# A change to a kernel

A Trainium2 kernel in raw Bass. Each change is traced through the code before it is run; then its result is given, and at the end why.

## The reference

~~~python
import numpy as np
import jax
import jax.numpy as jnp
def _softmax(x, axis=-1):
    return jax.nn.softmax(x, axis=axis)
def _gelu(x):
    return jax.nn.gelu(x, approximate=True)
def _silu(x):
    return jax.nn.silu(x)
def _sigmoid(x):
    return jax.nn.sigmoid(x)
def _layernorm(x, axis=-1, eps=1e-05):
    m = jnp.mean(x, axis=axis, keepdims=True)
    v = jnp.var(x, axis=axis, keepdims=True)
    return (x - m) / jnp.sqrt(v + eps)
def _scatter_add(tgt, idx, src, axis=0):
    return tgt.at[idx].add(src)
def _segment_sum(src, seg, n):
    return jax.ops.segment_sum(src, seg, n)
kernel_name = 'mk_macaron_d1_jaxref_r8_adf06d'
def setup_inputs(seed: int=0):
    np.random.seed(seed)
    _w = jnp.asarray
    def _L0_attn_setup():
        import jax, jax.numpy as jnp
        import numpy as np
        HIDDEN = 256
        NUM_HEADS = 16
        NUM_KV_HEADS = 4
        HEAD_DIM = 128
        ROPE_BASE = 10000.0
        def apply_rope(x):
            B, H, S, D = x.shape
            half = D // 2
            inv_freq = 1.0 / ROPE_BASE ** (jnp.arange(half, dtype=jnp.float32) / half)
            ang = jnp.arange(S, dtype=jnp.float32)[:, None] * inv_freq[None, :]
            cos = jnp.cos(ang).astype(x.dtype)
            sin = jnp.sin(ang).astype(x.dtype)
            x1, x2 = (x[..., :half], x[..., half:])
            return jnp.concatenate([x1 * cos - x2 * sin, x1 * sin + x2 * cos], axis=-1)
        key = jax.random.key(seed)
        ks = jax.random.split(key, 6)
        B, S = (2, 256)
        sd = 1.0 / np.sqrt(HIDDEN)
        x = jax.random.normal(ks[0], (B, S, HIDDEN), dtype=jnp.float32)
        wq = jax.random.normal(ks[1], (NUM_HEADS * HEAD_DIM, HIDDEN), dtype=jnp.float32) * sd
        wk = jax.random.normal(ks[2], (NUM_KV_HEADS * HEAD_DIM, HIDDEN), dtype=jnp.float32) * sd
        wv = jax.random.normal(ks[3], (NUM_KV_HEADS * HEAD_DIM, HIDDEN), dtype=jnp.float32) * sd
        wo = jax.random.normal(ks[4], (HIDDEN, NUM_HEADS * HEAD_DIM), dtype=jnp.float32) * sd
        key_weights = jnp.ones((NUM_HEADS,), dtype=jnp.float32)
        return {'x': x, 'wq': wq, 'wk': wk, 'wv': wv, 'wo': wo, 'key_weights': key_weights}
    _L0_attn_in = _L0_attn_setup()
    def _L0_ffn_setup():
        import jax, jax.numpy as jnp
        import numpy as np
        TOP_K = 2
        EPS = 1e-06
        key = jax.random.key(seed)
        ks = jax.random.split(key, 5)
        B, S, D, E = (4, 256, 256, 8)
        sd = 1.0 / np.sqrt(D)
        return {'x': jax.random.normal(ks[0], (B, S, D), jnp.float32), 'router_w': jax.random.normal(ks[1], (D, E), jnp.float32) * sd, 'router_b': jnp.zeros((E,), jnp.float32), 'expert_w': jax.random.normal(ks[2], (E, D, D), jnp.float32) * sd, 'expert_b': jnp.zeros((E, D), jnp.float32), 'proj_w': jax.random.normal(ks[3], (D, D), jnp.float32) * sd, 'proj_b': jnp.zeros((D,), jnp.float32), 'norm_w': jnp.ones((D,), jnp.float32)}
    _L0_ffn_in = _L0_ffn_setup()
    _d = {'L0_attn_x': _L0_attn_in['x'], 'L0_attn_wq': _L0_attn_in['wq'], 'L0_attn_wk': _L0_attn_in['wk'], 'L0_attn_wv': _L0_attn_in['wv'], 'L0_attn_wo': _L0_attn_in['wo'], 'L0_attn_key_weights': _L0_attn_in['key_weights'], 'L0_ffn_router_w': _L0_ffn_in['router_w'], 'L0_ffn_router_b': _L0_ffn_in['router_b'], 'L0_ffn_expert_w': _L0_ffn_in['expert_w'], 'L0_ffn_expert_b': _L0_ffn_in['expert_b'], 'L0_ffn_proj_w': _L0_ffn_in['proj_w'], 'L0_ffn_proj_b': _L0_ffn_in['proj_b'], 'L0_ffn_norm_w': _L0_ffn_in['norm_w']}
    _x0 = _d['L0_attn_x']
    _d['L0_attn_x'] = jax.random.normal(jax.random.fold_in(jax.random.key(seed), 1), (4, 512, 256), dtype=_x0.dtype)
    del _x0
    return _d
def reference(L0_attn_x, L0_attn_wq, L0_attn_wk, L0_attn_wv, L0_attn_wo, L0_attn_key_weights, L0_ffn_router_w, L0_ffn_router_b, L0_ffn_expert_w, L0_ffn_expert_b, L0_ffn_proj_w, L0_ffn_proj_b, L0_ffn_norm_w):
    def _L0_attn_ref(x, wq, wk, wv, wo, key_weights):
        import jax, jax.numpy as jnp
        import numpy as np
        HIDDEN = 256
        NUM_HEADS = 16
        NUM_KV_HEADS = 4
        HEAD_DIM = 128
        ROPE_BASE = 10000.0
        def apply_rope(x):
            B, H, S, D = x.shape
            half = D // 2
            inv_freq = 1.0 / ROPE_BASE ** (jnp.arange(half, dtype=jnp.float32) / half)
            ang = jnp.arange(S, dtype=jnp.float32)[:, None] * inv_freq[None, :]
            cos = jnp.cos(ang).astype(x.dtype)
            sin = jnp.sin(ang).astype(x.dtype)
            x1, x2 = (x[..., :half], x[..., half:])
            return jnp.concatenate([x1 * cos - x2 * sin, x1 * sin + x2 * cos], axis=-1)
        B, S, _ = x.shape
        g = NUM_HEADS // NUM_KV_HEADS
        scale = HEAD_DIM ** (-0.5)
        q = (x @ wq.T).reshape(B, S, NUM_HEADS, HEAD_DIM).transpose(0, 2, 1, 3)
        k = (x @ wk.T).reshape(B, S, NUM_KV_HEADS, HEAD_DIM).transpose(0, 2, 1, 3)
        v = (x @ wv.T).reshape(B, S, NUM_KV_HEADS, HEAD_DIM).transpose(0, 2, 1, 3)
        q = apply_rope(q)
        k = apply_rope(k)
        k = jnp.repeat(k, g, axis=1)
        v = jnp.repeat(v, g, axis=1)
        k = k * key_weights[None, :, None, None]
        scores = jnp.einsum('bhqd,bhkd->bhqk', q, k) * scale
        causal = jnp.triu(jnp.ones((S, S), dtype=bool), k=1)
        scores = jnp.where(causal, -jnp.inf, scores)
        attn = jax.nn.softmax(scores, axis=-1)
        out = jnp.einsum('bhqk,bhkd->bhqd', attn, v)
        out = out.transpose(0, 2, 1, 3).reshape(B, S, NUM_HEADS * HEAD_DIM)
        return out @ wo.T
    def _L0_ffn_ref(x, router_w, router_b, expert_w, expert_b, proj_w, proj_b, norm_w):
        import jax, jax.numpy as jnp
        import numpy as np
        TOP_K = 2
        EPS = 1e-06
        B, S, D = x.shape
        E = router_b.shape[0]
        logits = jnp.einsum('bsd,de->bse', x, router_w) + router_b
        topk_vals, topk_idx = jax.lax.top_k(logits, TOP_K)
        topk_w = jax.nn.softmax(topk_vals, axis=-1)
        full_w = jnp.sum(jax.nn.one_hot(topk_idx, E, dtype=x.dtype) * topk_w[..., None], axis=-2)
        xf = x.reshape(-1, D)
        h = jnp.einsum('td,edf->etf', xf, expert_w) + expert_b[:, None, :]
        expert_out = jax.nn.silu(h)
        combined = jnp.einsum('etf,te->tf', expert_out, full_w.reshape(-1, E)).reshape(B, S, D)
        out = jnp.einsum('bsd,df->bsf', combined, proj_w) + proj_b
        y = x + out
        rms = jnp.sqrt(jnp.mean(y * y, axis=-1, keepdims=True) + EPS)
        return norm_w * (y / rms)
    x = L0_attn_x
    x = x + 0.5 * _L0_ffn_ref(_layernorm(x, axis=-1), L0_ffn_router_w, L0_ffn_router_b, L0_ffn_expert_w, L0_ffn_expert_b, L0_ffn_proj_w, L0_ffn_proj_b, L0_ffn_norm_w)
    x = x + _L0_attn_ref(_layernorm(x, axis=-1), L0_attn_wq, L0_attn_wk, L0_attn_wv, L0_attn_wo, L0_attn_key_weights)
    x = x + 0.5 * _L0_ffn_ref(_layernorm(x, axis=-1), L0_ffn_router_w, L0_ffn_router_b, L0_ffn_expert_w, L0_ffn_expert_b, L0_ffn_proj_w, L0_ffn_proj_b, L0_ffn_norm_w)
    return x
_drawn_inputs = setup_inputs
def setup_inputs(seed=0):
    import zlib
    import numpy as np
    out = dict(_drawn_inputs(seed))
    spreads = {'L0_attn_key_weights': (1.0, 0.2),
     'L0_ffn_router_b': (0.0, 0.1),
     'L0_ffn_expert_b': (0.0, 0.271),
     'L0_ffn_proj_b': (0.0, 0.1),
     'L0_ffn_norm_w': (1.0, 0.2)}
    factors = {}
    for name, (base, spread) in spreads.items():
        noise = np.random.default_rng([zlib.crc32(name.encode()), seed]).standard_normal(out[name].shape)
        drawn = base * np.exp(spread * noise) if base else spread * noise
        out[name] = jnp.asarray(drawn.astype(out[name].dtype))
    for name, factor in factors.items():
        out[name] = (out[name] * factor).astype(out[name].dtype)
    return out
~~~

## The kernel

This version passes the check below. Parts that the changes do not touch are left out, as marked.

~~~python
from contextlib import ExitStack
import numpy as np
import concourse.bass as bass
from concourse import mybir
F32 = mybir.dt.float32
F32R = mybir.dt.float32r
U32 = mybir.dt.uint32
ALU = mybir.AluOpType
ACT = mybir.ActivationFunctionType
P = 128
D = 256
C = D // P
BATCH, SEQ = 4, 512
# ... lines 14 to 16 left out
HEADS, KV, HD = 16, 4, 128
G = HEADS // KV
# ... lines 19 to 23 left out
GW = C * QKV + G * D
COLS = C * E + C * D + E * C
ROWS = 2 * D + 2 * E + HEADS
# ... lines 27 to 34 left out
def ffn_phase(nc, tag, d, shared, step_sems, passed, first, split, out):
    x, ident, z, zh, zl, e_raw, wa_hi, wa_lo, cosT, sinT, ga, gb, gc, vT = shared
    raw_done, vt_done, wb_in, swap_in = step_sems
    with ExitStack() as ctx:
# ... lines 39 to 52 left out
        rows = sb("rows", [P, ROWS])
# ... lines 54 to 103 left out
        RING = len(ex_ps)
# ... lines 105 to 111 left out
        LAST = BATCH - 1
# ... lines 113 to 117 left out
        def _(sp):
# ... lines 119 to 135 left out
            for e in range(E):
                if first:
                    sp.dma_start(e_raw[:, e, :], d["expert_w"][e]).then_inc(e_in[e], 16)
                if e == 1:
                    sp.dma_start(rows[:], d["rows"].partition_broadcast(P)).then_inc(rows_in, 16)
# ... lines 141 to 174 left out
        def _(pool):
# ... lines 176 to 183 left out
            def residual(j):
                if first or not (isinstance(j, int) and j == 0):
                    pool.wait_ge(z_done, BT * (j - J0) + BT)
                pool.tensor_tensor(zres[:, bass.ds((j % 2) * BT, BT), :], z[:],
                                   p_bias.unsqueeze(1).to_broadcast([P, BT, D]), ALU.add).then_inc(zres_done, 1)
# ... lines 189 to 198 left out
            def add_rows(i):
                pool.wait_ge(xn_done, BT * i + BT)
                xb = x[:, bass.ds(i * BT, BT), :]
                pool.tensor_tensor(xb, xb, y[:], ALU.add).then_inc(x_done, 1)
            def body(i, prev, more):
# ... lines 204 to 209 left out
                for j, e in enumerate(SUMS if more else SUMS[:2]):
                    for f in range(C):
# ... lines 212 to 218 left out
                        pool.tensor_tensor(acc[:, f, :], acc[:, f, :], u_ring[n % 4][:], ALU.add).then_inc(acc_done, 1)
# ... lines 220 to 223 left out
                if not more:
                    for f in range(C):
                        e3, e4 = (u_ring[(C * e + f) % 4] for e in (3, 4))
                        pool.wait_ge(mult_done, MULT0 + C * E * i + C * 4 + f + 1)
                        pool.tensor_tensor(e4[:], e4[:], e3[:], ALU.add).then_inc(acc_done, 1)
                    for f in range(C):
# ... lines 230 to 232 left out
                        pool.tensor_tensor(e4[:], e4[:], last5[:, f, :], ALU.add).then_inc(acc_done, 1)
# ... lines 234 to 248 left out
        def _(dve):
            dve.sem_inc(mult_done, MULT0)
            def norm_stats(j):
# ... lines 252 to 260 left out
                dve.tensor_scalar(ve[:], mv[:, :, 1], LN_EPS, None, ALU.add).then_inc(ln_var, 1)
            def norm_rows(j):
# ... lines 263 to 268 left out
                for t in range(BT):
                    dve.tensor_scalar(z[:, t, :], x[:, bass.ds(b * BT + t, 1), :], mv[:, t, 0:1], rs[:, t:t + 1],
                                      ALU.subtract, ALU.mult).then_inc(z_done, 1)
            def z_rest(j):
                for c in range(C):
                    dve.wait_ge(zhi_done, C * (j - J0) + c + 1)
                    to = bass.ds(block_of(j) * SEQ, SEQ)
                    dve.tensor_tensor(zl[:, c, to], t_ps[c][:], zh[:, c, to].bitcast(F32), ALU.subtract).then_inc(zlo_done, 1)
            def gating(j):
# ... lines 278 to 280 left out
                dve.tensor_tensor(l0[:], lp[:, :, E:2 * E], r_bias.unsqueeze(1).to_broadcast([P, BT, E]),
                                  ALU.add).then_inc(gate, 1)
                dve.wait_ge(gate, g + 1)
                dve.tensor_tensor(lg[:], lp[:, :, 0:E], l0[:], ALU.add).then_inc(gate, 1)
# ... lines 285 to 288 left out
                dve.tensor_tensor(gap[:].unsqueeze(2), top[:, :, 0:1], top[:, :, 1:2], ALU.subtract).then_inc(gap_done, 1)
# ... lines 290 to 298 left out
                dve.tensor_scalar(w0[:], th[:], 0.5, 0.5, ALU.mult, ALU.add).then_inc(gate, 1)
                dve.tensor_scalar(w1[:], th[:], -0.5, 0.5, ALU.mult, ALU.add).then_inc(gate, 1)
# ... lines 301 to 304 left out
                dve.tensor_tensor(full[:], oh0[:], oh1[:], ALU.add).then_inc(gate, 1)
# ... lines 306 to 309 left out
                dve.tensor_tensor(fw[:, :, E:2 * E], full[:], full_hi[:].bitcast(F32), ALU.subtract).then_inc(fw_done, 1)
            def expert_rest(e):
                dve.wait_ge(e_hi_done, e + 1)
                dve.tensor_tensor(e_lo[:, e, :], e_raw[:, e, :], e_hi[:, e, :].bitcast(F32), ALU.subtract).then_inc(e_lo_done, 1)
            def sum_rest(i):
                for f in range(C):
                    dve.wait_ge(chi_done, C * i + f + 1)
                    dve.tensor_tensor(cl[:, f, :], acc[:, f, :], ch[:, f, :].bitcast(F32), ALU.subtract).then_inc(clo_done, 1)
            def add_sixth(f):
                e6, e7 = s_ring[(C * 6 + f) % 4], s_ring[(C * 7 + f) % 4]
                dve.wait_ge(mult_done, MULT0 + C * E * LAST + C * 7 + f + 1)
                dve.tensor_tensor(e7[:], e7[:], e6[:], ALU.add).then_inc(pair_done, 1)
            def add_middle(f):
# ... lines 323 to 325 left out
                dve.tensor_tensor(e7[:], e7[:], u_ring[(C * 4 + f) % 4][:], ALU.add).then_inc(pair_done, 1)
            def last_rest():
                for f in range(C):
                    dve.wait_ge(chi_done, C * BATCH + f + 1)
                    dve.tensor_tensor(cl_last[:, f, :], s_ring[(C * 7 + f) % 4][:], ch_last[:, f, :].bitcast(F32),
                                      ALU.subtract).then_inc(clo_done, 1)
            def add_last_residual(t):
# ... lines 333 to 336 left out
                dve.tensor_tensor(y[:, t, :], ex_ps[t][:, 0:D], zres[:, (LAST % 2) * BT + t, :], ALU.add).then_inc(yadd_done, 1)
            def add_residual(i, u):
# ... lines 339 to 342 left out
                dve.tensor_tensor(y[:, 2 * u:2 * u + 2, :], w_ps[u][:].rearrange("p (t d) -> p t d", t=2),
                                  zres[:, bass.ds((i % 2) * BT + 2 * u, 2), :], ALU.add).then_inc(yadd_done, 1)
            def mean_square(i):
                dve.wait_ge(sq_done, BT * i + BT)
                dve.tensor_scalar(ms[:], ss[:], 1.0 / D, RMS_EPS, ALU.mult, ALU.add).then_inc(rms, 1)
# ... lines 348 to 352 left out
            def group_rest(i, half):
                part = slice(half * GW // 2, (half + 1) * GW // 2)
                dve.wait_ge(a_hi_done, 2 * i + half + 1)
                dve.tensor_tensor(a_lo[:, part], a_raw[:, part], a_hi[:, part].bitcast(F32), ALU.subtract).then_inc(a_lo_done, 1)
            def body(i, prev, more):
# ... lines 358 to 371 left out
                for e in range(E):
# ... lines 373 to 393 left out
                    if e == 0 and not prev:
# ... lines 395 to 397 left out
                        dve.tensor_tensor(p_lo[:], p_raw, p_hi[:].bitcast(F32), ALU.subtract).then_inc(p_split, 1)
# ... lines 399 to 404 left out
                    if more and e in (5, 7):
                        dve.wait_ge(mult_done, MULT0 + C * E * i + C * e + C)
                        for f in range(C):
                            even, odd = u_ring[(C * (e - 1) + f) % 4], u_ring[(C * e + f) % 4]
                            dve.tensor_tensor(odd[:], odd[:], even[:], ALU.add).then_inc(pair_done, 1)
# ... lines 410 to 426 left out
            dve.tensor_tensor(r_hl[:, :, E:2 * E], r_raw, r_hl[:, :, 0:E].bitcast(F32), ALU.subtract).then_inc(r_split, 1)
# ... lines 428 to 455 left out
            for u in range(2):
                half = slice(2 * u, 2 * u + 2)
                dve.wait_ge(sq_done, BT * LAST + 2 * u + 2)
                dve.tensor_scalar(ms[:, half], ss[:, half], 1.0 / D, RMS_EPS, ALU.mult, ALU.add).then_inc(rms, 1)
            if first:
                z_rest(BATCH + 1)
            for u in range(2):
# ... lines 463 to 467 left out
                xb = x[:, LAST * BT + 2 * u:LAST * BT + 2 * u + 2, :]
                dve.tensor_tensor(xb, xb, y[:, 2 * u:2 * u + 2, :], ALU.add).then_inc(x_done, 1)
        @block.scalar
        def _(act):
            act.sem_inc(silu_done, SILU0)
            def z_lead(j):
                for c in range(C):
                    act.wait_ge(tz_done, C * (j - J0) + c + 1)
                    act.activation(zh[:, c, bass.ds(block_of(j) * SEQ, SEQ)], t_ps[c][:], ACT.Copy).then_inc(zhi_done, 1)
            def logits_out(j):
                act.wait_ge(rout_done, j + 1)
                act.activation(rT[:], t_ps[0][0:2 * E, :], ACT.Copy).then_inc(rT_done, 1)
# ... lines 480 to 482 left out
            def weights_out(j):
                act.wait_ge(tw_done, j + 1)
                act.activation(wT[:], t_ps[0][0:2 * E, :], ACT.Copy).then_inc(wT_done, 1)
            def expert_lead(e):
                if first:
                    act.wait_ge(e_in[e], 16)
                act.activation(e_hi[:, e, :], e_raw[:, e, :], ACT.Copy).then_inc(e_hi_done, 1)
# ... lines 490 to 496 left out
            def sum_lead(i):
                for f in range(C):
                    act.wait_ge(acc_done, ACC * i + (C if isinstance(i, int) and i == LAST else ACC - C) + f + 1)
                    act.activation(ch[:, f, :], acc[:, f, :], ACT.Copy).then_inc(chi_done, 1)
            def last_lead():
                for f in range(C):
                    act.wait_ge(pair_done, PAIRS * LAST + 2 * f + 2)
                    act.activation(ch_last[:, f, :], s_ring[(C * 7 + f) % 4][:], ACT.Copy).then_inc(chi_done, 1)
            def squares(i):
                for t in range(BT):
                    act.wait_ge(yadd_done, 2 * i + (t if isinstance(i, int) and i == LAST else t // 2) + 1)
                    act.activation(sq[:, t, :], y[:, t, :], ACT.Square, accum_out=ss[:, t:t + 1]).then_inc(sq_done, 1)
            def group_lead(i, half):
# ... lines 510 to 513 left out
                part = slice(half * GW // 2, (half + 1) * GW // 2)
                act.activation(a_hi[:, part], a_raw[:, part], ACT.Copy).then_inc(a_hi_done, 1)
            def step_out(k):
                act.wait_ge(ex_done, C * E * BATCH + k + 1)
                if k < NR:
                    if k == 0:
                        act.wait_ge(a_lo_done, C * KV)
                    act.activation(raw[k], step_ps[k][:], ACT.Copy).then_inc(raw_done, 1)
                else:
                    act.activation(vT[:], step_ps[k][:], ACT.Copy).then_inc(vt_done, 1)
            def body(i, prev, more):
# ... lines 525 to 536 left out
                else:
# ... lines 538 to 544 left out
                    act.activation(p_hi[:], p_raw, ACT.Copy).then_inc(e_hi_done, 1)
# ... lines 546 to 579 left out
        def _(pe):
# ... lines 581 to 606 left out
            def expert(i, e, chunks=range(C)):
                if isinstance(i, int) and i == 0:
                    pe.wait_ge(e_lo_done, e + 1)
                for f in chunks:
                    n = C * e + f
                    pe.wait_ge(silu_done, C * E * i + n + 1)
                    bank = ex_ps[n % RING][:]
# ... lines 614 to 628 left out
            def project(i):
                pe.wait_ge(clo_done, C * i + C)
                for u in range(2):
                    for t in range(2):
                        tok = slice((2 * u + t) * P, (2 * u + t + 1) * P)
# ... lines 634 to 639 left out
            def project_first():
                pe.wait_ge(clo_done, C * LAST + C)
                for t in range(BT):
                    pe.wait_ge(silu_done, C * E * BATCH + t + 1)
                    tok, o = slice(t * P, (t + 1) * P), ex_ps[t][:, 0:D]
# ... lines 645 to 648 left out
            def project_rest():
                for f in range(C):
                    pe.wait_ge(clo_done, C * BATCH + f + 1)
                    for t in range(BT):
                        tok, o = slice(t * P, (t + 1) * P), ex_ps[t][:, 0:D]
# ... lines 654 to 732 left out
def attention_phase(nc, d, shared, step_sems, passed, split):
    x, ident, z, zh, zl, _, wa_hi, wa_lo, cosT, sinT, ga, gb, gc, vT = shared
    raw_done, vt_done, wb_in, swap_in = step_sems
    wb, raw, swap = step_buffers(ga, gb, gc)
    with ExitStack() as ctx:
# ... lines 738 to 743 left out
        STEPS = KV * BATCH
# ... lines 745 to 747 left out
        FILL = (((0, 0, 4 * P),), ((1, 0, 3 * P), (3, 3 * P, P)), ((2, 0, 2 * P),))
        NF = len(FILL)
# ... lines 750 to 754 left out
        wo = [sb(f"wo{n}", [P, G, D], F32R) for n in range(2)]
        rot = [sb(f"rot{n}", [P, SEQ]) for n in range(2)]
        kh, kl = sb("kh", [P, 2, SEQ], F32R), sb("kl", [P, 2, SEQ], F32R)
        qh, ql = sb("qh", [P, G, SEQ], F32R), sb("ql", [P, G, SEQ], F32R)
        vh, vl = sb("vh", [P, BT, HD], F32R), sb("vl", [P, BT, HD], F32R)
        sm = [sb(f"sm{n}", [P, TRI]) for n in range(2)]
        pr = [sb(f"pr{n}", [P, TRI]) for n in range(2)]
        low, tot, inv = ([sb(f"{n}{k}", [P, BT]) for k in range(2)] for n in ("low", "tot", "inv"))
        pth = [sb(f"pth{n}", [P, TRI], F32R) for n in range(2)]
        ptl = [sb(f"ptl{n}", [P, TRI], F32R) for n in range(2)]
        oh, ol = sb("oh", [P, G, SEQ], F32R), sb("ol", [P, G, SEQ], F32R)
        pj = [ps(f"pj{n}", [P, SEQ]) for n in range(2)]
        sc = [ps(f"sc{n}", [P, SEQ]) for n in range(3)]
        pt = [ps(f"pt{n}", [P, SEQ]) for n in range(2)]
        o_ps = ps("o", [P, SEQ])
        PLACE = {3: (0, 0), 2: (1, 0), 0: (1, 3 * P), 1: (2, 0)}
        mask_in, wa_in, wo_in = (sem(n) for n in ("mask_in", "wa_in", "wo_in"))
        ln_stats, ln_aggr, ln_var, rstd_done, z_done = (sem(n) for n in ("ln_stats", "ln_aggr", "ln_var", "rstd_done", "z_done"))
# ... lines 773 to 776 left out
        ex_done, hi_done, lo_done, oh_done, ol_done = (sem(n) for n in ("ex_done", "hi_done", "lo_done", "oh_done", "ol_done"))
        mx_done, inv_done, nm_done, xu_done = (sem(n) for n in ("mx_done", "inv_done", "nm_done", "xu_done"))
        sin_done, sum_done, ql_done, early = (sem(n) for n in ("sin_done", "sum_done", "ql_done", "early"))
        NORMS = ((0, BATCH - 2, pj), (1, BATCH - 1, pj), (2, 0, sc[:2]))
        EARLY = 3
        WA0 = 32
        LO0 = 2
        OL0 = 1
        K, Q0, V, Q1, VT, Q2, Q3 = range(7)
        BANK = {K: 0, Q0: 1, V: 0, Q1: 1, VT: 0, Q2: 1, Q3: 1}
        OUT_BANK = (1, 0)
# ... lines 788 to 791 left out
        TAIL = BASE + FULL * (STEPS - 3)
        def proj_fill(t, k):
            if isinstance(t, int) and t == 0:
                return BEFORE
            if k in (K, Q0):
                if isinstance(t, int) and t < 3:
                    return 1 + k if t == 1 else BEFORE + 5 + k
                return BASE + FULL * (t - 3) + 7 + k
            if isinstance(t, int) and t == 1:
                return BEFORE + 1 + [Q1, V, Q2, Q3, None, None, VT].index(k)
            if isinstance(t, int) and t == STEPS - 1 and k == VT:
                return TAIL + FULL - 2
            return BASE + FULL * (t - 2) + 1 + NEXT.index(k)
        def out_fill(s, u):
            if isinstance(s, int) and s >= STEPS - 2:
                return TAIL + FULL - 2 + 2 * (s - (STEPS - 2)) + u + 1
# ... lines 808 to 810 left out
        def _(sp):
# ... lines 812 to 815 left out
            def load_wo(g):
                for n in range(2):
                    sp.dma_start(wo[n][:].rearrange("p h n -> p (h n)").bitcast(F32),
# ... lines 819 to 841 left out
            last = BATCH * (KV - 1)
# ... lines 843 to 847 left out
        def _(pool):
            def rest(s, r):
                pool.wait_ge(qh_done, NR * s + r + 1)
                to, lead = ((kl, kh) if r == 0 else (ql, qh))
                k = bass.ds(s % 2, 1) if r == 0 else slice(r - 1, r)
                pool.tensor_tensor(to[:, k, :], rot[r % 2][:].unsqueeze(1), lead[:, k, :].bitcast(F32),
                                   ALU.subtract).then_inc(ql_done, 1)
            def rotate(s, r):
# ... lines 856 to 864 left out
                if isinstance(s, int) and s == 0 and r == EARLY:
                    pool.wait_ge(qh_done, EARLY)
                pool.tensor_tensor(rot[r % 2][:], rot[r % 2][:], swap[r], ALU.add).then_inc(sum_done, 1)
# ... lines 868 to 870 left out
            def rope(s):
                rotate(s, 0)
                for r in range(1, NR):
                    rest(s, r - 1)
# ... lines 875 to 880 left out
            for r in range(EARLY + 1, NR):
                rest(0, r - 1)
# ... lines 883 to 885 left out
            with pool.Fori(1, STEPS) as s:
                rest(s - 1, NR - 1)
                rope(s)
            rest(STEPS - 1, NR - 1)
            rstd(2)
        @block.vector
        def _(dve):
            dve.sem_inc(wa_in, WA0)
            dve.sem_inc(lo_done, LO0)
            dve.sem_inc(ol_done, OL0)
            def norm_stats(k, b, banks):
                if k == 2:
                    dve.wait_ge(xu_done, 2 * (STEPS - BATCH + b + 1))
# ... lines 899 to 904 left out
                dve.tensor_scalar(ve[:, k], mv[:, k, :, 1], LN_EPS, None, ALU.add).then_inc(ln_var, 1)
            def norm_rows(k, b, banks):
# ... lines 907 to 909 left out
                for t in range(BT):
                    dve.tensor_scalar(z[:, t, :], x[:, b * BT + t, :], mv[:, k, t, 0:1], rs[:, k, t:t + 1],
                                      ALU.subtract, ALU.mult).then_inc(z_done, 1)
            def z_rest(k, b, banks):
                for c in range(C):
                    dve.wait_ge(zhi_done, C * k + c + 1)
                    to = slice(b * SEQ, (b + 1) * SEQ)
                    dve.tensor_tensor(zl[:, c, to], banks[c][:], zh[:, c, to].bitcast(F32), ALU.subtract).then_inc(zlo_done, 1)
            def mask_min(n, h):
                for k, i in enumerate(QT):
                    bank, col = PLACE[i]
                    if k == 0 and not (isinstance(n, int) and n < 2):
                        dve.wait_ge(ex_done, BT * (n - 1)).then_inc(passed, 1)
                    if col == 0:
                        dve.wait_ge(sc_ready, 3 * n + bank + 1).then_inc(passed, 1)
                    w = (i + 1) * P
                    dve.tensor_tensor_reduce(out=sm[h % 2][:, OFF[i]:OFF[i] + w], in0=sc[bank][:, col:col + w],
                                             in1=mask[:, SEQ - w:SEQ], scale=1.0, scalar=3e38, op0=ALU.add, op1=ALU.min,
# ... lines 928 to 932 left out
                for i in range(BT):
                    a = pr[h % 2][:, OFF[i]:OFF[i] + (i + 1) * P]
                    dve.tensor_scalar(a, a, inv[h % 2][:, i:i + 1], None, ALU.mult).then_inc(nm_done, 1)
            def prob_rest(n, h, k):
                dve.wait_ge(hi_done, NF * n + k + 1)
                cols = slice(FCOL[k], FCOL[k] + FLEN[k])
                dve.tensor_tensor(ptl[h % 2][:, cols], pt[(NF * h + k) % 2][:, 0:FLEN[k]], pth[h % 2][:, cols].bitcast(F32),
                                  ALU.subtract).then_inc(lo_done, 1)
            def out_rest(n, h):
                dve.wait_ge(oh_done, n + 1)
                dve.tensor_tensor(ol[:, h, :], o_ps[:], oh[:, h, :].bitcast(F32), ALU.subtract).then_inc(ol_done, 1)
            def value_rest(s):
# ... lines 945 to 955 stand in the diff
                    h1, h2 = (h + 1) % G, (h + 2) % G
                    more1, more2 = not last or h + 1 < G, not last or h + 2 < G
                    if more2:
                        mask_min(n + 2, h2)
# ... lines 960 to 962 left out
                    if first and h < 2:
                        norm_rows(*NORMS[h])
                    if last and h == 2:
                        norm_rows(*NORMS[2])
# ... lines 967 to 978 stand in the diff
                        prob_rest(n + 1, h1, 2)
                    if first and h < 2:
                        z_rest(*NORMS[h])
                    if last and h == 2:
# ... lines 983 to 986 left out
            def early_sum(r):
# ... lines 988 to 990 left out
                dve.tensor_tensor(rot[r % 2][:], rot[r % 2][:], swap[r], ALU.add).then_inc(sum_done, 1)
            def early_rest(r):
                to, lead = (kl[:, 0, :], kh[:, 0, :]) if r == 0 else (ql[:, r - 1, :], qh[:, r - 1, :])
                dve.wait_ge(qh_done, r + 1)
                dve.tensor_tensor(to, rot[r % 2][:], lead.bitcast(F32), ALU.subtract).then_inc(ql_done, 1)
# ... lines 996 to 1013 left out
            normalise(1, 1)
            prob_rest(0, 0, 2)
            value_rest(0)
            step(0, True, False)
# ... lines 1018 to 1024 stand in the diff
                for c in range(C):
                    act.wait_ge(tz_done, C * k + c + 1)
                    act.activation(zh[:, c, b * SEQ:(b + 1) * SEQ], banks[c][:], ACT.Copy).then_inc(zhi_done, 1)
            def raw_out(s, r):
                if not (isinstance(s, int) and s == 0):
                    act.wait_ge(sum_done, NR * (s - 1) + r + 1)
                act.wait_ge(pj_ready, proj_fill(s, QFILL[r]))
                act.activation(raw[r], pj[BANK[QFILL[r]]][:], ACT.Copy).then_inc(raw_done, 1)
            def rotated_lead(s, r):
                act.wait_ge(sum_done, NR * s + r + 1)
                to = kh[:, bass.ds(s % 2, 1), :] if r == 0 else qh[:, r - 1:r, :]
                act.activation(to, rot[r % 2][:].unsqueeze(1), ACT.Copy).then_inc(qh_done, 1)
            def value_out(s):
                act.wait_ge(pj_ready, proj_fill(s, V))
                act.activation(vT[:], pj[BANK[V]][:], ACT.Copy).then_inc(vt_done, 1)
            def value_lead(s):
                act.wait_ge(pj_ready, proj_fill(s, VT))
                act.activation(vh[:].rearrange("p t d -> p (t d)"), pj[BANK[VT]][:], ACT.Copy).then_inc(vh_done, 1)
            def exps(n, h, tiles=QT):
                for i in tiles:
                    k = QT.index(i)
                    act.wait_ge(mx_done, BT * n + k + 1)
                    if k == 0 and not (isinstance(n, int) and n < 2):
                        act.wait_ge(pt_ready, NF * (n - 1))
                    cols = slice(OFF[i], OFF[i] + (i + 1) * P)
                    act.activation(pr[h % 2][:, cols], sm[h % 2][:, cols], ACT.Exp, bias=low[h % 2][:, i:i + 1],
                                   scale=-1.0, accum_out=tot[h % 2][:, i:i + 1]).then_inc(ex_done, 1)
            def prob_lead(n, h, k):
                act.wait_ge(pt_ready, NF * n + k + 1)
                cols = slice(FCOL[k], FCOL[k] + FLEN[k])
                act.activation(pth[h % 2][:, cols], pt[(NF * h + k) % 2][:, 0:FLEN[k]], ACT.Copy).then_inc(hi_done, 1)
            def out_lead(n, h):
                act.wait_ge(o_ready, n + 1)
                act.activation(oh[:, h, :], o_ps[:], ACT.Copy).then_inc(oh_done, 1)
            def step(s, first, ahead):
                for h in range(G):
                    n = G * s + h
                    h1, h2 = (h + 1) % G, (h + 2) % G
                    more1, more2 = ahead or h + 1 < G, ahead or h + 2 < G
                    if more2:
                        exps(n + 2, h2, QT[:1])
                    if more1:
# ... lines 1067 to 1071 left out
                    if h == 0 and ahead:
# ... lines 1073 to 1076 left out
                    if h in (1, 2) and ahead:
                        raw_out(s + 1, h + 2)
                    if h == G - 1 and ahead == 2:
                        raw_out(s + 2, 0)
                        raw_out(s + 2, 1)
                    if h == 0 and ahead:
                        rotated_lead(s + 1, 0)
                    if h == 0 and ahead and not first:
                        rotated_lead(s + 1, 1)
                    out_lead(n, h)
                    if h == G - 1 and ahead:
                        value_lead(s + 1)
                    if more1:
                        prob_lead(n + 1, h1, 2)
                    if h > 0 and ahead:
                        rotated_lead(s + 1, h + 1)
                    if first and h < 2:
                        z_lead(*NORMS[h])
                    if first and h == 0:
                        rotated_lead(s + 1, 1)
                    if not ahead and h == 2:
# ... lines 1098 to 1114 left out
            with act.Fori(1, STEPS - 2) as s:
                step(s, False, 2)
            step(STEPS - 2, False, 1)
            step(STEPS - 1, False, 0)
        @block.tensor
        def _(pe):
            def transpose_z(k, b, banks):
# ... lines 1122 to 1126 left out
                if k == 2:
                    pe.wait_ge(mx_done, BT * G * STEPS)
# ... lines 1129 to 1132 left out
            def project(s, fill, col):
                b = bass.ds((s % BATCH) * SEQ, SEQ)
                (hi, lo), col = (wa, col) if col < 2 * HD else (wb, col - 2 * HD)
                w = slice(col, col + HD)
                bank = pj[BANK[fill]][:]
                for c in range(C):
                    pe.matmul(bank, hi[:, c, w], zh[:, c, b], start=(c == 0), stop=False)
                    pe.matmul(bank, hi[:, c, w], zl[:, c, b], start=False, stop=False)
                    r = pe.matmul(bank, lo[:, c, w], zh[:, c, b], start=False, stop=(c == C - 1))
                r.then_inc(pj_ready, 1)
            def key(t):
                pe.wait_ge(wa_in, 32 * (t // BATCH) + WA0)
                if isinstance(t, int) and t == 2:
                    pe.wait_ge(vt_done, 2)
                elif not isinstance(t, int) or t > 2:
                    pe.wait_ge(xu_done, 2 * (t - 3) + 2)
                project(t, K, 0)
            def query(t, h):
                if h == 0 and not (isinstance(t, int) and t == 1):
# ... lines 1152 to 1154 left out
                if h == 2 and not (isinstance(t, int) and t < 2):
                    pe.wait_ge(xu_done, 2 * (t - 2) + 1)
                elif h > 0:
                    pe.wait_ge(raw_done, NR * t + h + 1)
                project(t, (Q0, Q1, Q2, Q3)[h], (h + 1) * HD)
            def value(t):
                pe.wait_ge(vl_done, t)
                project(t, V, (G + 1) * HD)
            def value_T(t, after_key):
# ... lines 1164 to 1166 left out
                elif t > 0:
                    pe.wait_ge(xu_done, 2 * (t - 2) + 2)
                for k in range(BT):
                    r = pe.transpose(pj[BANK[VT]][:, k * P:(k + 1) * P], vT[:, k * P:(k + 1) * P], ident[:])
                r.then_inc(pj_ready, 1)
            def scores(n, s, h):
                pe.wait_ge(ql_done, NR * s + h + 2)
                key_row = bass.ds(s % 2, 1)
                for i in QT:
                    bank, col = PLACE[i]
                    if col == 0 and not (isinstance(n, int) and n == 0):
                        pe.wait_ge(mx_done, BT * (n - 1) + (1, 3, 4)[bank])
                    w = (i + 1) * P
                    o, q = sc[bank][:, col:col + w], slice(i * P, (i + 1) * P)
# ... lines 1181 to 1186 left out
            def transpose_p(n, h, fills):
                for k in fills:
                    if k == 0:
                        pe.wait_ge(nm_done, BT * n + BT)
                    pe.wait_ge(lo_done, NF * n + k + 1)
                    for kt, col, _ in FILL[k]:
                        for i in range(kt, BT):
                            r = pe.transpose(pt[(NF * h + k) % 2][:, col + (i - kt) * P:col + (i - kt + 1) * P],
                                             pr[h % 2][:, OFF[i] + kt * P:OFF[i] + (kt + 1) * P], ident[:])
                    r.then_inc(pt_ready, 1)
            def weigh(n, s, h):
                pe.wait_ge(ol_done, n + 1)
                if h == 0:
                    pe.wait_ge(vl_done, s + 1)
                for k in range(NF):
                    pe.wait_ge(lo_done, LO0 + NF * n + k + 1)
                    for kt, col, w in FILL[k]:
                        o = o_ps[:, kt * P:SEQ]
                        a = slice(FCOL[k] + col, FCOL[k] + col + w)
                        end = k == NF - 1
                        pe.matmul(o, vh[:, kt, :], pth[h % 2][:, a], start=(kt == 0), stop=False)
# ... lines 1208 to 1219 stand in the diff
                        else:
                            pe.wait_ge(vl_done, STEPS)
                    elif u == 0:
                        pe.wait_ge(raw_done, NR * (s + 2) + 3)
                    else:
# ... lines 1225 to 1231 stand in the diff
                            r = pe.matmul(o, ol[:, h, tok], wo[0][:, h, :], start=False, stop=(h == heads[-1]))
                    r.then_inc(pj_ready, 1)
            def step(s, first, ahead):
                for h in range(G):
                    n = G * s + h
                    h1, h2 = (h + 1) % G, (h + 2) % G
                    more1, more2 = ahead or h + 1 < G, ahead or h + 2 < G
                    if more2:
                        scores(n + 2, s if h + 2 < G else s + 1, h2)
                    if more1:
                        transpose_p(n + 1, h1, (0, 1))
                    if h == 0:
                        if ahead:
# ... lines 1245 to 1251 stand in the diff
                        query(s + 1, h + 1)
                    elif ahead == 2:
# ... lines 1254 to 1261 stand in the diff
                        transpose_p(n + 1, h1, (2,))
                    if first and h < 2:
                        transpose_z(*NORMS[h])
                    if not ahead and h == 2:
# ... lines 1266 to 1271 left out
            transpose_p(0, 0, range(NF))
            step(0, True, 2)
            with pe.Fori(1, STEPS - 2) as s:
                step(s, False, 2)
            step(STEPS - 2, False, 1)
            step(STEPS - 1, False, 0)
            output(STEPS - 1, range(G - 1, G))
def macaron_kernel(nc, d, out):
    with ExitStack() as ctx:
        shared = [ctx.enter_context(nc.sbuf_tensor(name, shape, dt)) for name, shape, dt in (
            ("x", [P, TILES, D], F32),
            ("ident", [P, P], F32),
            ("z", [P, BT, D], F32),
            ("zh", [P, C, TOKENS], F32R),
            ("zl", [P, C, TOKENS], F32R),
            ("e_raw", [P, E, C * D], F32),
# ... lines 1288 to 1292 left out
            ("gb", [P, GW], F32R),
            ("gc", [P, GW], F32R),
            ("vT", [P, SEQ], F32))]
        step_sems = [ctx.enter_context(nc.semaphore(n)) for n in
                     ("raw_done", "vt_done", "wb_in", *(f"swap_in{r}" for r in range(G + 1)))]
# ... lines 1298 to 1321 left out
def kernel(**inputs):
# ... lines 1323 to 1325 left out
    wq, wk, wv, wo = (a[f"L0_attn_{n}"] for n in ("wq", "wk", "wv", "wo"))
    groups = []
    for g in range(KV):
        rows = np.concatenate([wk[g * HD:(g + 1) * HD], wq[g * G * HD:(g + 1) * G * HD], wv[g * HD:(g + 1) * HD]])
        qkv = rows.T.reshape(C, P, QKV).transpose(1, 0, 2).reshape(P, C * QKV)
        og = wo[:, g * G * HD:(g + 1) * G * HD].T.reshape(G, HD, D).transpose(1, 0, 2).reshape(P, G * D)
        groups.append(np.concatenate([qkv, og], axis=1))
    arrays = {
        "x": a["L0_attn_x"].reshape(TOKENS, D),
# ... lines 1335 to 1350 left out
~~~

## The check

Each version is built for the chip and then run in the instruction-level simulator with its race detector on. The run must end, and the outputs must be finite and agree with the reference within bounds. A version can fail by a data race, a semaphore race, a deadlock, NaN or inf, wrong values, a read of memory that it has not written, or a refusal by the build. The simulator fills memory that was never written with NaN and refuses most reads of bytes that still belong to an earlier tile. The race detector takes semaphore waits and drains, with what follows from them, as order. Queue order serves between TensorE's matmuls and transposes, except in the row-tile case below; on another engine it does not order a compute instruction's write after an earlier compute instruction's read, whatever the distance. It also counts as data races, when nothing orders them, two engines on one PSUM bank and 32-partition quadrant, reads included; two matmuls from different row tiles of one tiling mode into one bank and quadrant; and two Pool instructions in which different Q7 cores both read or both write the same 16 partitions, the cores being counted from each operand's start partition. A wait on an engine's compute instruction covers its earlier compute instructions. Most reads of SBUF or PSUM bytes last written under another tensor's name are refused, padding included.

## Change 1, to the kernel above

~~~diff
--- before.py
+++ after.py
@@ -945,11 +945,14 @@
                 dve.wait_ge(vh_done, s + 1)
                 dve.tensor_tensor(vl[:].rearrange("p t d -> p (t d)"), pj[BANK[VT]][:],
                                   vh[:].rearrange("p t d -> p (t d)").bitcast(F32), ALU.subtract).then_inc(vl_done, 1)
-            def add_output(s, part=0):
-                for u in range(2):
+            def add_output(s, halves=(0, 1), part=0):
+                for u in halves:
                     dve.wait_ge(pj_ready, out_fill(s, u) + 2 * part)
                     xb = x[:, bass.ds((s % BATCH) * BT + 2 * u, 2), :]
-                    dve.tensor_tensor(xb, pj[OUT_BANK[u]][:].rearrange("p (t d) -> p t d", t=2), xb, ALU.add).then_inc(xu_done, 1)
+                    rows = pt[u] if part else pj[OUT_BANK[u]]
+                    if part:
+                        dve.wait_ge(xu_done, 2 * s + u + 1)
+                    dve.tensor_tensor(xb, rows[:].rearrange("p (t d) -> p t d", t=2), xb, ALU.add).then_inc(xu_done, 1)
             def step(s, first, last):
                 for h in range(G):
                     n = G * s + h
@@ -967,12 +970,16 @@
                     if more2:
                         normalise(n + 2, h2)
                     if h == 0 and not first:
-                        add_output(s - 1)
-                    if last and h == 0:
+                        add_output(s - 1, (0,) if last else (0, 1))
+                    if h == 1 and last:
+                        add_output(s - 1, (1,))
+                    if last and h == 1:
                         norm_stats(*NORMS[2])
                     if h == G - 1 and last:
-                        add_output(s)
+                        add_output(s, (0,))
                     out_rest(n, h)
+                    if h == G - 1 and last:
+                        add_output(s, (1,))
                     if h == G - 1 and not last:
                         value_rest(s + 1)
                     if more1:
@@ -1018,7 +1025,7 @@
             with dve.Fori(1, STEPS - 1) as s:
                 step(s, False, False)
             step(STEPS - 1, False, True)
-            add_output(STEPS - 1, 1)
+            add_output(STEPS - 1, part=1)
         @block.scalar
         def _(act):
             def z_lead(k, b, banks):
@@ -1208,12 +1215,15 @@
                         pe.matmul(o, vh[:, kt, :], ptl[h % 2][:, a], start=False, stop=False)
                         r = pe.matmul(o, vl[:, kt, :], pth[h % 2][:, a], start=False, stop=end)
                 r.then_inc(o_ready, 1)
-            def output(s, heads=range(G)):
+            def output(s, heads=range(G), halves=(0, 1)):
                 pe.wait_ge(wo_in, 32 * (s // BATCH) + 32)
                 pe.wait_ge(ol_done, OL0 + G * s + heads[-1] + 1)
-                for u in range(2):
-                    if isinstance(s, int) and s == STEPS - 1:
-                        pe.wait_ge(xu_done, 2 * (s if heads[0] else s - 1) + u + 1)
+                for u in halves:
+                    bank = pt[u] if heads[0] else pj[OUT_BANK[u]]
+                    if heads[0]:
+                        pe.wait_ge(lo_done, LO0 + NF * G * STEPS)
+                    elif isinstance(s, int) and s == STEPS - 1:
+                        pe.wait_ge(xu_done, 2 * (s - 1) + u + 1)
                     elif isinstance(s, int) and s == STEPS - 2:
                         if u == 0:
                             pe.wait_ge(raw_done, NR * STEPS)
@@ -1225,7 +1235,7 @@
                         pe.wait_ge(vt_done, s + 3)
                     for t in range(2):
                         tok = slice((2 * u + t) * P, (2 * u + t + 1) * P)
-                        o = pj[OUT_BANK[u]][:, t * D:(t + 1) * D]
+                        o = bank[:, t * D:(t + 1) * D]
                         for h in heads:
                             pe.matmul(o, oh[:, h, tok], wo[0][:, h, :], start=(h == heads[0]), stop=False)
                             pe.matmul(o, oh[:, h, tok], wo[1][:, h, :], start=False, stop=False)
@@ -1245,7 +1255,9 @@
                             query(s + 1, 1)
                             value(s + 1)
                         if not first:
-                            output(s - 1)
+                            output(s - 1, halves=(0, 1) if ahead else (0,))
+                    elif h == 1 and not ahead:
+                        output(s - 1, halves=(1,))
                     elif h < G - 1 and ahead:
                         if first:
                             pe.wait_ge(zlo_done, C * h)
@@ -1254,8 +1266,10 @@
                         key(s + 2)
                         query(s + 2, 0)
                     elif h == G - 1 and not ahead:
-                        output(s, range(G - 1))
+                        output(s, range(G - 1), (0,))
                     weigh(n, s, h)
+                    if h == G - 1 and not ahead:
+                        output(s, range(G - 1), (1,))
                     if h == G - 1 and ahead:
                         value_T(s + 1, ahead == 2)
                     if more1:
~~~

### Trace

**Step 1. Hunks in order.**
- `add_output` gains `halves`. With `part` set it reads `pt[u]` instead of `pj[OUT_BANK[u]]` and first waits on `xu_done`.
- DVE `step`: in the last step `add_output(s - 1)` is split, half 0 at h 0 and half 1 at h 1. `norm_stats(*NORMS[2])` moves from h 0 to h 1. `add_output(s)` is split around `out_rest`.
- The tail call becomes `add_output(STEPS - 1, part=1)`.
- PE `output` gains `halves`. The final head goes to `pt[u]` after a `lo_done` wait.
- The matmul destination becomes `bank[...]`.
- PE `step`: in the last step `output(14)` half 1 moves to h 1, and `output(15, range(3))` half 1 moves behind `weigh(63)`.

Constants: STEPS = 4·4 = 16, G = 4, NF = 3, BT = 4, LO0 = 2, OL0 = 1, so n runs 60..63 in step 15.

**Step 2. Do the `pj_ready` counts still match?** PE issues its last fills as (14,0), (14,1), (15,0), (15,1), then the part-1 pair. `out_fill` gives TAIL+FULL-2 plus 1, 2, 3, 4, and `+ 2 * part` gives 5, 6. DVE consumes them in that same order, so each wait names the right fill.

**Step 3. `xu_done`.** After step 13's output it is 28. (14,0) makes 29, (14,1) 30, (15,0) 31, (15,1) 32. PE before (15,0) waits 2·14+0+1 = 29, and before (15,1) waits 30; these are the reads of banks 1 and 0 that must be over. The part-1 waits are 31 and 32, exactly the earlier writes to the same x rows. All increments come from DVE in order.

**Step 4. Is `pt[u]` free when the final head writes it?** The wait is `LO0 + NF * G * STEPS` = 2+192 = 194, which means all 192 `prob_rest` calls are done. Each waited for its `hi_done`, so ACT's reads are covered too. `pt` is [P, 512] fp32, one bank. Two sequential groups share it; the second `start` clears written-bits only, and by the Trainium skill's PSUM page that leaves the data of the finished first group. The DVE read waits for `pj_ready`, and one PSUM input plus one SBUF input is legal. No conflict here.

**Step 5. Could the new order deadlock?** At h 3, PE runs `output(15, range(3), (0,))`, which needs `ol_done` 1+60+2+1 = 64, given by `out_rest(62)` at h 2. DVE `add_output(15, (0,))` needs only that fill. Next `weigh(63)` needs `ol_done` 64 and `lo_done` up to 194, both from h 2. `out_rest(63)` follows it through ACT. PE half 1 needs `xu_done` 30, already given at h 1. The final output needs `ol_done` 65, from `out_rest(63)`, which precedes DVE's half-1 wait. `norm_stats` at h 1 still precedes `norm_rows` at h 2, and its wait is 2·13 = 26, long met. No cycle appears. The omitted lines of `norm_stats` cannot be checked.

**Step 6. What do the postponed matmuls read?** `output` reads `oh[:, h, tok]` and `ol[:, h, tok]` for h 0..3. These tensors are `[P, G, SEQ]`, one copy, indexed by head and not by step. Before the change both halves of `output(14)` ran ahead of `weigh(60)`. Now at h 0 PE issues `output(14, halves=(0,))`, then `weigh(60, 15, 0)`, and only at h 1 `output(14, halves=(1,))`.

`weigh(60)` ends with `o_ready` reaching 61. ACT's `out_lead(60, 0)` waits only `o_ready` ≥ 61 and writes `oh[:, 0, :]`, all 512 columns. DVE's `out_rest(60, 0)` then writes `ol[:, 0, :]`. Half 1 of output 14 needs columns 256..511 of head 0 from step 14 (n = 56). Nothing keeps those values.

**Step 7. Is this a race, or an ordered overwrite?** PE's order between `weigh(60)` and the late half is `transpose_p(61, 1, (2,))`, then at h 1 `scores(63)`, `transpose_p(62, 2, (0, 1))`, `output(14, (1,))`. In `transpose_p(62)`, fill 1 waits `lo_done` ≥ 3·62+1+1 = 188. With LO0 = 2 that is 186 `prob_rest` calls, all of n = 0..61, including `prob_rest(61, 1, 2)`.

DVE issues that call in h 0 of step 15 under `if more1`, after `out_rest(60, 0)`, which itself waited `oh_done` ≥ 61, ACT's write. A wait on an engine's compute instruction covers its earlier compute instructions. So both the `oh` and `ol` overwrites of head 0 are ordered before the late matmuls. The earlier half-0 reads are ordered before the overwrite through `weigh(60)` and `o_ready`. The race detector has nothing to report on this pair.

**Step 8. Do other heads clash?** `oh[:, 1, :]` is rewritten by `out_lead(61)`, which needs `weigh(61)`, issued after the late half. That is ordered and harmless. For `output(15, range(3), (1,))` after `weigh(63)`, only head slot 3 is rewritten while slots 0..2 are read. That move is sound.

**Step 9. Does the wrong slot show in the output?** Step 14 is batch 2, KV group 3. For tokens 256..511 of batch 2, query head 12's contribution is replaced by batch 3's head 12 output. The values are finite and properly written under the same names, so no NaN and no refused read follows. Roughly, attention output per element near 0.1, times sqrt(128) and wo's 1/16 scale, gives an error of several hundredths per element in x. That feeds the second FFN with its top-2 routing, where some tokens may also change experts. The kernel's high/low splitting suggests a check far tighter than this.

**Step 10. Weighing.** The counts, bank reuse and `pt` reuse close, and no deadlock is seen. The one fault is certain on every schedule: the late half of `output(14)` reads head 0 after step 15 has replaced it. Since the overwrite is ordered by `lo_done` ≥ 188, the forecast is a run that ends without a race report and then differs from the reference.

Verdict before the run: it gives wrong values (chance of passing: 3 in 100).

### Result

The version gave wrong values.

~~~text
output 0 (4, 512, 256): relative error 2.072e-02 (under 2e-2 is asked for); farthest at (2, 447, 248): -1.2861367464065552 for -0.37734103202819824
~~~

## Trying a fix

Step 6 found this fault: the relative error 2.072e-02, farthest at (2, 447, 248), lies in batch 2, tokens 256..511, the postponed half of `output(14)`. Its matmuls must precede `weigh(60)`, whose result replaces head 0; DVE's split additions can stay.

~~~diff
--- before.py
+++ after.py
@@ -1256,7 +1256,5 @@
                             value(s + 1)
                         if not first:
-                            output(s - 1, halves=(0, 1) if ahead else (0,))
-                    elif h == 1 and not ahead:
-                        output(s - 1, halves=(1,))
+                            output(s - 1)
                     elif h < G - 1 and ahead:
                         if first:
~~~

Both halves of `output(14)` now read head 0 before `weigh(60)` lets `o_ready` reach 61. The `pj_ready` order is unchanged. Half 1 waits for `vl_done` 16, given in step 14, and bank 0 stays untouched until `xu_done` 30, so DVE may still add it at h 1. The `pt` reuse and the split of `output(15)` remain. The left-out lines are the main risk, and it is small. Chance of passing: 95 in 100.

The patched version passed the check.

The run confirms that issuing both halves of `output(14)` before `weigh(60)` cures the fault; it was not run on a chip. Given up is one part of the change, the delay of that output's half 1 on TensorE to h 1. DVE's split additions, the split of `output(15)` and the `pt` banks stay, though no run tested any of them alone.

## Why change 1 failed

The deciding rule comes from the code: a slot must not be rewritten before its last reader. `oh` and `ol` have one slot per head and none per step, so every read of step 14's head 0 must be issued before `weigh(60)` lets its successor through.

Before the change, `output(s - 1)` issued both halves before `weigh(n, s, h)`. In the changed version the semaphores order the overwrite before the late half on a chip as well, so it would be harmed too (not run).

The trace in hindsight. The forecast was right. Step 6 decided it by noting that the tensors are indexed "by head and not by step", and step 7 recounts correctly why no race was reported. Step 9 is false in "The kernel's high/low splitting suggests a check far tighter than this": the bound is 2e-2, which the error only just exceeds. Its "several hundredths" was a guess; the final output's farthest element is off by about 0.91, and whether changed expert routing caused that is not shown. Step 5 left `norm_stats` partly open because lines are left out. The result settles that no race or deadlock came first. The patched version keeps DVE's split additions, the moved `norm_stats`, the split of `output(15)` and the `pt` banks, and it passed.

To carry over. When part of a consumer is moved past a producer of the next step, check for each operand whether its buffer has a slot per step or its overwrite waits for the moved part; semaphores that order the overwrite before the late read turn the fault into wrong values with no race report.
